# A change to a kernel

A Trainium2 kernel in raw Bass. Each change is traced through the code before it is run; then its result is given, and at the end why.

## The inputs

From the reference program:

~~~python
kernel_name = 'mk_adj_resnorm_d1_adj_r2_4fe635'
_drawn_inputs = setup_inputs
def setup_inputs(seed: int=0):
    np.random.seed(seed)
    _w = jnp.asarray
    def _rec_inputs():
        import jax
        import jax.numpy as jnp
        _gk = jax.random.key(seed)
        x = 7.22e-05 + 1 * jax.random.normal(jax.random.fold_in(_gk, 1), (32, 256, 256), jnp.float32)
        _a = jax.random.bernoulli(jax.random.fold_in(_gk, 2), 0.0625, (32, 256, 256))
        _a = jnp.logical_or(_a, jnp.swapaxes(_a, -1, -2))
        _a = jnp.logical_or(_a, jnp.eye(256, dtype=bool))
        _af = _a.astype(jnp.float32)
        _af = _af * jax.random.uniform(jax.random.fold_in(_gk, 3), (32, 256, 256), jnp.float32, 0.05, 1)
        adj = _af
        return (x, adj)
    x, adj = _rec_inputs()
    def _L0_gnn_setup():
        import jax, jax.numpy as jnp
        import numpy as np
        EMBED_DIM = 256
        NUM_HEADS = 8
        HEAD_DIM = EMBED_DIM // NUM_HEADS
        SCALE = HEAD_DIM ** (-0.5)
        B, S = (16, 512)
        key = jax.random.key(seed)
        ks = jax.random.split(key, 12)
        init = lambda k, shape: jax.random.normal(k, shape, dtype=jnp.float32) * EMBED_DIM ** (-0.5)
        return {'x': jax.random.normal(ks[0], (B, S, EMBED_DIM), dtype=jnp.float32), 'adj_matrix': jax.random.uniform(ks[1], (B, S, S), dtype=jnp.float32), 'bond_matrix': jax.random.uniform(ks[2], (B, S, S), dtype=jnp.float32), 'Wq': init(ks[3], (EMBED_DIM, EMBED_DIM)), 'bq': jnp.zeros((EMBED_DIM,), jnp.float32), 'Wk': init(ks[4], (EMBED_DIM, EMBED_DIM)), 'bk': jnp.zeros((EMBED_DIM,), jnp.float32), 'Wv': init(ks[5], (EMBED_DIM, EMBED_DIM)), 'bv': jnp.zeros((EMBED_DIM,), jnp.float32), 'Wo': init(ks[6], (EMBED_DIM, EMBED_DIM)), 'bo': jnp.zeros((EMBED_DIM,), jnp.float32), 'seq_len': S}
    _L0_gnn_all = _L0_gnn_setup()
    _L0_gnn_in = {k: v for k, v in _L0_gnn_all.items() if k in ('Wq', 'bq', 'Wk', 'bk', 'Wv', 'bv', 'Wo', 'bo')}
    del _L0_gnn_all
    return {'x': x, 'adj': adj, 'L0_gnn_Wq': _L0_gnn_in['Wq'], 'L0_gnn_bq': _L0_gnn_in['bq'], 'L0_gnn_Wk': _L0_gnn_in['Wk'], 'L0_gnn_bk': _L0_gnn_in['bk'], 'L0_gnn_Wv': _L0_gnn_in['Wv'], 'L0_gnn_bv': _L0_gnn_in['bv'], 'L0_gnn_Wo': _L0_gnn_in['Wo'], 'L0_gnn_bo': _L0_gnn_in['bo']}
def setup_inputs(seed=0):
    import zlib
    import numpy as np
    out = dict(_drawn_inputs(seed))
    spreads = {'L0_gnn_bq': (0.0, 0.457),
     'L0_gnn_bk': (0.0, 0.57),
     'L0_gnn_bv': (0.0, 0.1),
     'L0_gnn_bo': (0.0, 0.1)}
    factors = {}
    for name, (base, spread) in spreads.items():
        noise = np.random.default_rng([zlib.crc32(name.encode()), seed]).standard_normal(out[name].shape)
        drawn = base * np.exp(spread * noise) if base else spread * noise
        out[name] = jnp.asarray(drawn.astype(out[name].dtype))
    for name, factor in factors.items():
        out[name] = (out[name] * factor).astype(out[name].dtype)
    return out
~~~

## The kernel

This version passes the check below.

~~~python
from contextlib import ExitStack
import concourse.bass as bass
from concourse import mybir
from concourse.alu_op_type import AluOpType as ALU
ACT = mybir.ActivationFunctionType
AXIS = mybir.AxisListType
F32 = mybir.dt.float32
F32R = mybir.dt.float32r
P = 128
B, S, E = 32, 256, 256
H, D = 8, 32
T = S // P
J = P // D
PAIRS = B // 2
EPS = 1e-5
LOWEST = -3.4028234e38
FACTOR = 2.0 * float(D) ** -0.5
RING = 4
TURNED = 12
KQ_SLOTS = {(0, 5): (0, 0), (0, 6): (0, 1), (1, 0): (1, 0), (1, 3): (1, 1),
            (1, 5): (2, 0), (1, 6): (2, 1), (0, 0): (3, 0), (0, 3): (3, 1)}
KQ_CUT_SLOTS = {(0, 7): 0, (1, 4): 1, (1, 7): 2, (0, 4): 3}
X_SLOTS = {(0, 1): 0, (0, 2): 1}
ON_ACT = (0, 4)
TERMS = [(a, b, t) for a, b in ((0, 0), (0, 1), (1, 0)) for t in range(T)]
def build(nc, x, x_t, adj, adj_t, wq, wk, wv, wo, bq, bk, bv, bo, out):
    ctx = ExitStack()
    with ctx:
        def sb(name, shape, dt=F32):
            return ctx.enter_context(nc.sbuf_tensor(name, shape, dt))
        def bank(name):
            return ctx.enter_context(nc.psum_tensor(name, [P, 512], F32))
        def sem(name):
            return ctx.enter_context(nc.semaphore(name))
        xt = sb("xt", [P, T, 2 * S])
        xt_parts = sb("xt_parts", [P, 2, 2, T, 2 * S], F32R)
        xr = sb("xr", [P, 2, 2, T, E])
        adj_rows = sb("adj_rows", [P, 2, 2, T, S])
        w_parts = sb("w_parts", [P, 2, 4, T, E], F32R)
        b_q, b_k, b_v = (sb(f"b_{n}", [P, T]) for n in "qkv")
        b_o = sb("b_o", [1, E])
        bias = sb("bias", [P, E])
        whole = sb("whole", [P, 2, 512])
        parts = sb("parts", [P, 4, T * 512], F32R)
        stack = sb("stack", [P, 2, 2, J, T * 512], F32R)
        v = sb("v", [P, 2, 2, T, E])
        top = sb("top", [P, 2, H, T])
        low_top = sb("low_top", [P, 2, H, T])
        sums = sb("sums", [P, 2, T, H])
        shares = sb("shares", [P, T, H])
        probs = sb("probs", [P, RING, T * S])
        turned_probs = sb("turned_probs", [P, TURNED, T * S])
        wide = sb("wide", [P, T, H, D])
        inverse = sb("inverse", [P, 2 * S])
        context = sb("context", [P, 2 * S])
        ctx_parts = sb("ctx_parts", [P, 2, 2, 2, S], F32R)
        y = sb("y", [P, 2, T, E])
        stats = sb("stats", [P, T, 6])
        mean_var = sb("mean_var", [P, T, 2])
        scale = sb("scale", [P, 4, T])
        result = sb("result", [P, 2, T, E])
        ident = sb("ident", [P, P])
        ones = sb("ones", [1, P])
        w_whole = turned_probs[:, 8:12, :].rearrange("p w (t e) -> p w t e", t=T)
        row_bank = [bank(f"row_bank{n}") for n in range(2)]
        turn_bank = [bank(f"turn_bank{n}") for n in range(2)]
        ctx_bank = bank("ctx_bank")
        inv_bank = bank("inv_bank")
        proj_bank = bank("proj_bank")
        out_bank = bank("out_bank")
        weight_in = [sem(f"weight_in_{n}") for n in "kqvo"]
        biases_in = sem("biases_in")
        x_in, adj_in, stored = (
            [sem(f"{name}{n}") for n in range(2)] for name in ("x_in", "adj_in", "stored"))
        xt_in, xt_high, xt_low = sem("xt_in"), sem("xt_high"), sem("xt_low")
        w_high, w_cut = sem("w_high"), sem("w_cut")
        stacked = [[[sem(f"stacked{n}_{w}_{j}") for j in range(J)] for w in "kq"] for n in range(2)]
        cleared, ident_cleared, ident_ready = sem("cleared"), sem("ident_cleared"), sem("ident_ready")
        bias_made, bias_ready = sem("bias_made"), sem("bias_ready")
        kq_made, kq_out, kq_high, kq_low = sem("kq_made"), sem("kq_out"), sem("kq_high"), sem("kq_low")
        v_made, v_ready = sem("v_made"), sem("v_ready")
        rows_made, rows_used, top_ready = sem("rows_made"), sem("rows_used"), sem("top_ready")
        probs_ready, turned = sem("probs_ready"), sem("turned")
        moved_dve, moved_act = sem("moved_dve"), sem("moved_act")
        shares_ready, widened, inv_made = sem("shares_ready"), sem("widened"), sem("inv_made")
        ctx_made, inverted, ctx_ready = sem("ctx_made"), sem("inverted"), sem("ctx_ready")
        ctx_high, ctx_low = sem("ctx_high"), sem("ctx_low")
        out_made, y_ready, stats_ready, mean_ready = (
            sem("out_made"), sem("y_ready"), sem("stats_ready"), sem("mean_ready"))
        var_added, sd_inverted, scale_ready = sem("var_added"), sem("sd_inverted"), sem("scale_ready")
        x_ready, result_ready = sem("x_ready"), sem("result_ready")
        def flat(tile):
            return tile.rearrange("p a b c -> p (a b c)")
        out_d = out.rearrange("b (t p) e -> b p t e", p=P)
        def wait(eng, what, value):
            if value > 0:
                eng.wait_ge(what, value)
        def head(pair, which, o, b):
            j, t = o // T, o % T
            return stack[:, pair % 2, which, j, t * 512 + b * S:t * 512 + (b + 1) * S]
        def kq_bank(pair, c):
            return (*row_bank, *turn_bank)[c] if pair == 0 else proj_bank
        def wait_moved(eng, g, o):
            if o < 0:
                g, o = g - 1, o + H
            if o in ON_ACT:
                wait(eng, moved_act, len(ON_ACT) * g + ON_ACT.index(o) + 1)
            else:
                wait(eng, moved_dve, (H - len(ON_ACT)) * g + o + 1 - sum(n < o for n in ON_ACT))
        def run_steps(step):
            for g in range(B + 3):
                step(g)
        def is_graph(g):
            return 0 <= g < B
        def is_pair(g):
            return 0 <= g // 2 < PAIRS
        def kq_ahead(g, o):
            return 3 if g % 2 else 4 if o >= 5 else 2
        def parted(a, n):
            order = "p t (c d j) -> p (t c) j d" if n < 2 else "p t (c j d) -> p (t c) j d"
            return w_parts[:, a, n].rearrange(order, c=T, j=J)
        def whole_weights(n):
            return w_whole[:, n].rearrange("p t (c j d) -> p (t c) j d", c=T, j=J)
        def fill(eng, pair, which, j):
            for group in range(J):
                part = group % 2 if which == 0 else group // 2
                eng.dma_start(stack[group::J, pair % 2, which, j, :].bitcast(F32),
                              parts[j::J, 2 * which + part, :].bitcast(F32)
                              ).then_inc(stacked[pair % 2][which][j], 16)
        block = ctx.enter_context(nc.Block())
        @block.sync
        def _(sp):
            sp.dma_start(xt[:].rearrange("p t s -> p (t s)"), x_t[0]).then_inc(xt_in, 16)
            for n, dram in enumerate((wk, wq, wv, wo)):
                sp.dma_start(w_whole[:, n], dram).then_inc(weight_in[n], 16)
                if n == 0:
                    for tile, bias_dram in ((b_k, bk), (b_q, bq)):
                        sp.dma_start(tile[:], bias_dram.rearrange("(j d) t -> d j t", j=J)).then_inc(biases_in, 16)
            for tile, dram in ((b_v, bv), (b_o, bo)):
                sp.dma_start(tile[:], dram).then_inc(biases_in, 16)
            def load_x_t(pair):
                if pair > 0:
                    sp.wait_ge(xt_low, 2 * pair)
                sp.dma_start(xt[:].rearrange("p t s -> p (t s)"), x_t[pair]).then_inc(xt_in, 16)
            def fill_stacks(pair):
                for which in range(2):
                    sp.wait_ge(kq_low, 4 * pair + 2 * which + 2)
                    for j in range(J):
                        if pair > 1:
                            sp.wait_ge(rows_made, 8 * (2 * pair - 3) + 2 * j + 2)
                        if pair > 0 or which == 0 or j >= J // 2:
                            fill(sp, pair, which, j)
            def step(g):
                if g % 2 == 0:
                    return
                if is_pair(g + 5):
                    load_x_t((g + 5) // 2)
                if is_pair(g + 3):
                    fill_stacks((g + 3) // 2)
            load_x_t(1)
            fill_stacks(0)
            load_x_t(2)
            fill_stacks(1)
            run_steps(step)
        @block.tensor
        def _(pe):
            def rows(n, o):
                if o % T == 0:
                    for which in range(2):
                        pe.wait_ge(stacked[(n // 2) % 2][which][o // T],
                                   (n // 4) * (J * 16) + J * 16)
                wait(pe, rows_used, 8 * n + o - 1)
                if n == 0 and o == 0:
                    pe.wait_ge(kq_out, 4)
                q, key = head(n // 2, 1, o, n % 2), head(n // 2, 0, o, n % 2)
                for t in range(T):
                    last = nc.tensor.matmul(row_bank[o % 2][:, t * S:(t + 1) * S], q[:, t * P:(t + 1) * P], key,
                                            start=(t == 0), stop=True, skip_group_check=True)
                last.then_inc(rows_made, 1)
            def turn_probs(g, o):
                pe.wait_ge(probs_ready, 8 * g + o + 1)
                if g == 0 and o == 0:
                    pe.wait_ge(ident_ready, 1)
                wait_moved(pe, g, o - 2)
                for t in range(T):
                    for c in range(T):
                        last = nc.tensor.transpose(turn_bank[o % 2][:, c * S + t * P:c * S + (t + 1) * P],
                                                   probs[:, o % RING, t * S + c * P:t * S + (c + 1) * P], ident[:])
                last.then_inc(turned, 1)
            def project_kq(pair, c, half_):
                if c == 0:
                    pe.wait_ge((xt_high, xt_low)[half_], 2 * pair + 2)
                if half_ == 0:
                    if pair == 0:
                        if c in (0, 2):
                            pe.wait_ge(w_high, c // 2 + 1)
                    else:
                        pe.wait_ge(kq_out, 4 * pair + c)
                features = slice((c % 2) * P, (c % 2 + 1) * P)
                terms = len(TERMS) // 2
                for n, (b, a, t) in enumerate(TERMS[half_ * terms:(half_ + 1) * terms]):
                    if pair == 0 and c in (0, 2) and half_ == 0 and n == 2:
                        pe.wait_ge(w_cut, c // 2 + 1)
                    last = nc.tensor.matmul(kq_bank(pair, c)[:], w_parts[:, a, c // 2, t, features],
                                            xt_parts[:, pair % 2, b, t, :], start=(half_ == 0 and n == 0),
                                            stop=(half_ == 1 and n == terms - 1), skip_group_check=True)
                if half_ == 1:
                    last.then_inc(kq_made, 1)
            def project_v(n):
                if n == 0:
                    pe.wait_ge(w_cut, 3)
                    pe.wait_ge(bias_ready, 1)
                wait(pe, y_ready, n - 3)
                wait(pe, v_ready, n)
                for tile in range(T):
                    nodes = slice((n % 2) * S + tile * P, (n % 2) * S + (tile + 1) * P)
                    for i, (a, c, t) in enumerate(TERMS):
                        last = nc.tensor.matmul(out_bank[:, tile * E:(tile + 1) * E],
                                                xt_parts[:, (n // 2) % 2, a, t, nodes],
                                                w_parts[:, c, 2, t, :], start=(tile == 0 and i == 0),
                                                stop=(i == len(TERMS) - 1), skip_group_check=True)
                last.then_inc(v_made, 1)
            def turn_shares(g):
                pe.wait_ge(widened, g + 1)
                wait(pe, inverted, g)
                for half_ in range(2):
                    for t in range(T):
                        last = nc.tensor.transpose(inv_bank[:, half_ * S + t * P:half_ * S + (t + 1) * P],
                                                   wide[:, t, J * half_:J * (half_ + 1), :].rearrange("p h d -> p (h d)"),
                                                   ident[:])
                last.then_inc(inv_made, 1)
            def weigh_v(g):
                pe.wait_ge(v_ready, g + 1)
                wait(pe, ctx_ready, g)
                for o in (H - 1, *ON_ACT):
                    wait_moved(pe, g, o)
                for half_ in range(2):
                    for t in range(T):
                        for o in range(J * half_, J * half_ + J):
                            c = D * (o % J)
                            last = nc.tensor.matmul(ctx_bank[c:c + D, half_ * S:(half_ + 1) * S],
                                                    v[:, (g // 2) % 2, g % 2, t, o * D:(o + 1) * D],
                                                    turned_probs[:, (H * g + o) % TURNED, t * S:(t + 1) * S], start=(t == 0),
                                                    stop=(t == T - 1), tile_position=(0, c), skip_group_check=True)
                last.then_inc(ctx_made, 1)
            def project_out(g):
                pe.wait_ge(ctx_low, g + 1)
                pe.wait_ge(v_ready, min(g + 4, B))
                wait(pe, y_ready, g)
                for n in range(T):
                    nodes = slice(n * P, (n + 1) * P)
                    for i, (a, b, f) in enumerate(TERMS):
                        last = nc.tensor.matmul(out_bank[:, n * E:(n + 1) * E], ctx_parts[:, g % 2, a, f, nodes],
                                                w_parts[:, b, 3, f, :], start=(n == 0 and i == 0),
                                                stop=(i == len(TERMS) - 1), skip_group_check=True)
                last.then_inc(out_made, 1)
            def make_bias():
                pe.wait_ge(cleared, 1)
                pe.wait_ge(biases_in, 4 * 16)
                pe.wait_ge(weight_in[3], 16)
                nc.tensor.matmul(out_bank[:, 0:E], ones[0:1, :], b_o[:], start=True, stop=False)
                for f in range(T):
                    last = nc.tensor.matmul(out_bank[:, 0:E], b_v[:, f:f + 1].to_broadcast([P, P]),
                                            w_whole[:, 3, f, :], start=False, stop=(f == T - 1))
                last.then_inc(bias_made, 1)
            for c in range(4):
                for half_ in range(2):
                    project_kq(0, c, half_)
            make_bias()
            for half_ in range(2):
                project_kq(1, 0, half_)
            project_v(0)
            rows(0, 0)
            rows(0, 1)
            for half_ in range(2):
                project_kq(1, 1, half_)
            rows(0, 2)
            rows(0, 3)
            project_v(1)
            for half_ in range(2):
                project_kq(1, 2, half_)
            def step(g):
                for o in range(H):
                    if is_graph(g):
                        turn_probs(g, o)
                    if o < 4 and is_graph(g):
                        rows(g, o + 4)
                    if o >= 4 and is_graph(g + 1):
                        rows(g + 1, o - 4)
                    if (g % 2, o) in KQ_SLOTS:
                        ahead = kq_ahead(g, o)
                        if is_pair(g + ahead):
                            project_kq((g + ahead) // 2, *KQ_SLOTS[g % 2, o])
                    if o == 1 and is_graph(g - 1):
                        weigh_v(g - 1)
                    if o == 2 and is_graph(g - 1):
                        turn_shares(g - 1)
                    if o == 4 and is_graph(g + 2):
                        project_v(g + 2)
                    if o == 7 and is_graph(g - 1):
                        project_out(g - 1)
            run_steps(step)
        @block.vector
        def _(dve):
            def reduce_rows(n, o):
                if o == 0:
                    dve.wait_ge(adj_in[(n // 2) % 2], (n // 4) * 16 + 16)
                wait(dve, turned, 8 * n + o - RING + 1)
                dve.wait_ge(rows_made, 8 * n + o + 1)
                for t in range(T):
                    last = nc.vector.tensor_tensor_reduce(
                        probs[:, o % RING, t * S:(t + 1) * S], row_bank[o % 2][:, t * S:(t + 1) * S],
                        adj_rows[:, (n // 2) % 2, n % 2, t, :], FACTOR, LOWEST, ALU.mult, ALU.max,
                        top[:, n % 2, o, t:t + 1])
                last.then_inc(rows_used, 1)
            def lower_top(n, o):
                dve.wait_ge(rows_used, 8 * n + o + 1)
                nc.vector.tensor_reduce(low_top[:, n % 2, o, :], top[:, n % 2, o, :].unsqueeze(2), AXIS.X, ALU.max,
                                        negate=True).then_inc(top_ready, 1)
            def move_turned(g, o):
                dve.wait_ge(turned, 8 * g + o + 1)
                wait(dve, ctx_made, (H * g + o - TURNED) // H + 1)
                nc.vector.tensor_copy(turned_probs[:, (H * g + o) % TURNED, :], turn_bank[o % 2][:]).then_inc(moved_dve, 1)
            def divide(g):
                dve.wait_ge(probs_ready, H * g + H)
                wait(dve, widened, g)
                nc.vector.reciprocal(shares[:], sums[:, g % 2]).then_inc(shares_ready, 1)
            def scale_context(g):
                dve.wait_ge(ctx_made, g + 1)
                dve.wait_ge(inverted, g + 1)
                wait(dve, ctx_low, g)
                nc.vector.tensor_tensor(context[:], ctx_bank[:], inverse[:], ALU.mult).then_inc(ctx_ready, 1)
            def add_residual(g):
                dve.wait_ge(out_made, g + 1)
                dve.wait_ge(x_ready, g + 1)
                wait(dve, result_ready, g - 1)
                nc.vector.tensor_tensor(y[:, g % 2].rearrange("p t e -> p (t e)"), out_bank[:],
                                        xr[:, (g // 2) % 2, g % 2].rearrange("p t e -> p (t e)"),
                                        ALU.add).then_inc(y_ready, 1)
            def row_stats(g, t):
                dve.wait_ge(y_ready, g + 1)
                nc.vector.bn_stats(stats[:, t, :], y[:, g % 2, t, :]).then_inc(stats_ready, 1)
            def aggregate(g):
                dve.wait_ge(stats_ready, T * (g + 1))
                wait(dve, scale_ready, g)
                for t in range(T):
                    last = nc.vector.bn_aggr(mean_var[:, t, :], stats[:, t, :])
                last.then_inc(mean_ready, 1)
            nc.vector.memset(scale[:, 1, :], -0.5)
            nc.vector.memset(ones[:], 1.0).then_inc(cleared, 1)
            for t in range(T):
                dve.wait_ge(xt_high, t + 1)
                nc.vector.tensor_tensor(xt_parts[:, 0, 1, t, :], xt[:, t, :], xt_parts[:, 0, 0, t, :].bitcast(F32),
                                        ALU.subtract).then_inc(xt_low, 1)
            for n in range(4):
                dve.wait_ge(w_high, n + 1)
                nc.vector.tensor_tensor(parted(1, n), whole_weights(n), parted(0, n).bitcast(F32),
                                        ALU.subtract).then_inc(w_cut, 1)
            dve.wait_ge(bias_made, 1)
            nc.vector.tensor_copy(bias[:], out_bank[:, 0:E]).then_inc(bias_ready, 1)
            for o in range(3):
                reduce_rows(0, o)
                lower_top(0, o)
            def step(g):
                for o in range(H):
                    if o < 5 and is_graph(g):
                        reduce_rows(g, o + 3)
                    if o >= 5 and is_graph(g + 1):
                        reduce_rows(g + 1, o - 5)
                    if is_graph(g) and o not in ON_ACT:
                        move_turned(g, o)
                    if o < 5 and is_graph(g):
                        lower_top(g, o + 3)
                    if o >= 5 and is_graph(g + 1):
                        lower_top(g + 1, o - 5)
                    if o == 0 and is_graph(g - 2):
                        add_residual(g - 2)
                    if o in (1, 2) and is_graph(g - 2):
                        row_stats(g - 2, o - 1)
                    if o == 3 and is_graph(g - 2):
                        aggregate(g - 2)
                    if o == 4 and is_graph(g - 1):
                        scale_context(g - 1)
                    if o == 6 and is_graph(g):
                        divide(g)
            run_steps(step)
        @block.scalar
        def _(act):
            def load_masks(pair):
                wait(act, rows_used, 16 * (pair - 1))
                act.dma_start(flat(adj_rows[:, pair % 2]), adj[pair]).then_inc(adj_in[pair % 2], 16)
            def load_x(pair):
                wait(act, y_ready, 2 * (pair - 1))
                act.dma_start(flat(xr[:, pair % 2]), x[pair]).then_inc(x_in[pair % 2], 16)
            def exp(n, o):
                act.wait_ge(top_ready, 8 * n + o + 1)
                for t in range(T):
                    tile = probs[:, o % RING, t * S:(t + 1) * S]
                    last = nc.scalar.activation(tile, tile, ACT.Exp, bias=low_top[:, n % 2, o, t:t + 1],
                                                accum_out=sums[:, n % 2, t, o:o + 1])
                last.then_inc(probs_ready, 1)
            def move_turned(g, o):
                act.wait_ge(turned, 8 * g + o + 1)
                wait(act, ctx_made, (H * g + o - TURNED) // H + 1)
                if g == 1:
                    act.wait_ge(bias_ready, 1)
                nc.scalar.copy(turned_probs[:, (H * g + o) % TURNED, :], turn_bank[o % 2][:]).then_inc(moved_act, 1)
            def copy_inverse(g):
                act.wait_ge(inv_made, g + 1)
                wait(act, ctx_ready, g)
                nc.scalar.copy(inverse[:], inv_bank[:]).then_inc(inverted, 1)
            def cut_x(pair, t):
                if t == 0:
                    act.wait_ge(xt_in, 16 * pair + 16)
                    wait(act, v_made, 2 * pair - 2)
                nc.scalar.copy(xt_parts[:, pair % 2, 0, t, :], xt[:, t, :]).then_inc(xt_high, 1)
            def read_kq(pair, c):
                act.wait_ge(kq_made, 4 * pair + c + 1)
                wait(act, kq_low, 4 * pair + c - 1)
                if pair == 0 and c == 0:
                    act.wait_ge(biases_in, 4 * 16)
                b = (b_k if c < 2 else b_q)[:, c % 2:c % 2 + 1]
                nc.scalar.activation(whole[:, c % 2, :], kq_bank(pair, c)[:], ACT.Identity, bias=b).then_inc(kq_out, 1)
            def copy_v(n):
                act.wait_ge(v_made, n + 1)
                nc.scalar.copy(v[:, (n // 2) % 2, n % 2].rearrange("p t e -> p (t e)"),
                               out_bank[:]).then_inc(v_ready, 1)
            def store(g):
                act.wait_ge(result_ready, g + 1)
                act.dma_start(out_d[g], result[:, g % 2]).then_inc(stored[g % 2], 16)
            for n in range(2):
                act.sem_inc(stored[n], 16)
            nc.scalar.preload_act_table_set("natural_log_exp_and_others")
            for t in range(T):
                cut_x(0, t)
            for n in range(4):
                act.wait_ge(weight_in[n], 16)
                nc.scalar.copy(parted(0, n), whole_weights(n)).then_inc(w_high, 1)
            load_masks(0)
            for c in range(4):
                read_kq(0, c)
                act.wait_ge(kq_out, c + 1)
                nc.scalar.copy(parts[:, 2 * (c // 2), (c % 2) * 512:(c % 2 + 1) * 512],
                               whole[:, c % 2, :]).then_inc(kq_high, 1)
            for t in range(T):
                cut_x(1, t)
            act.wait_ge(kq_low, 4)
            for j in range(J // 2):
                fill(act, 0, 1, j)
            read_kq(1, 0)
            copy_v(0)
            exp(0, 0)
            exp(0, 1)
            read_kq(1, 1)
            copy_v(1)
            read_kq(1, 2)
            def step(g):
                for o in range(H):
                    if o < 6 and is_graph(g):
                        exp(g, o + 2)
                    if o >= 6 and is_graph(g + 1):
                        exp(g + 1, o - 6)
                    if is_graph(g) and o in ON_ACT:
                        move_turned(g, o)
                    if o == 1 and g % 2 == 0 and is_pair(g + 2):
                        load_masks((g + 2) // 2)
                    if o == 2 and g % 2 == 0 and is_pair(g):
                        load_x(g // 2)
                    if (g % 2, o) in KQ_CUT_SLOTS:
                        ahead = kq_ahead(g, o)
                        if is_pair(g + ahead):
                            read_kq((g + ahead) // 2, KQ_CUT_SLOTS[g % 2, o])
                    if o == 3 and is_graph(g - 1):
                        copy_inverse(g - 1)
                    if o == 5 and is_graph(g + 2):
                        copy_v(g + 2)
                    if (g % 2, o) in X_SLOTS and is_pair(g + 4):
                        cut_x((g + 4) // 2, X_SLOTS[g % 2, o])
                    if o == 2 and is_graph(g - 3):
                        store(g - 3)
            run_steps(step)
            for n in range(2):
                act.wait_ge(stored[n], 16 * (B // 2) + 16)
        @block.gpsimd
        def _(pool):
            def cut_kq(pair, c):
                cut = slice((c % 2) * 512, (c % 2 + 1) * 512)
                pool.wait_ge(kq_out, 4 * pair + c + 1)
                if c % 2 == 0:
                    if pair > 0:
                        for j in range(J):
                            pool.wait_ge(stacked[(pair - 1) % 2][c // 2][j], ((pair - 1) // 2 + 1) * (J * 16))
                if pair > 0:
                    nc.gpsimd.tensor_copy(parts[:, 2 * (c // 2), cut], whole[:, c % 2, :]).then_inc(kq_high, 1)
                pool.wait_ge(kq_high, 4 * pair + c + 1)
                nc.gpsimd.tensor_tensor(parts[:, 2 * (c // 2) + 1, cut], whole[:, c % 2, :],
                                        parts[:, 2 * (c // 2), cut].bitcast(F32),
                                        ALU.subtract).then_inc(kq_low, 1)
            def low_x(pair, t):
                pool.wait_ge(xt_high, 2 * pair + t + 1)
                nc.gpsimd.tensor_tensor(xt_parts[:, pair % 2, 1, t, :], xt[:, t, :], xt_parts[:, pair % 2, 0, t, :].bitcast(F32),
                                        ALU.subtract).then_inc(xt_low, 1)
            def spread_shares(g):
                pool.wait_ge(shares_ready, g + 1)
                wait(pool, inv_made, g)
                nc.gpsimd.tensor_copy(wide[:].rearrange("p t h d -> p (t h) d"),
                                      shares[:].rearrange("p t h -> p (t h)").unsqueeze(2).to_broadcast([P, T * H, D])
                                      ).then_inc(widened, 1)
            def cut_context(g):
                high, low = (ctx_parts[:, g % 2, n].rearrange("p f s -> p (f s)") for n in range(2))
                pool.wait_ge(ctx_ready, g + 1)
                wait(pool, out_made, g - 1)
                nc.gpsimd.tensor_copy(high, context[:]).then_inc(ctx_high, 1)
                pool.wait_ge(ctx_high, g + 1)
                nc.gpsimd.tensor_tensor(low, context[:], high.bitcast(F32), ALU.subtract).then_inc(ctx_low, 1)
            def add_bias(pair, b):
                if b == 0:
                    if pair == 0:
                        pool.wait_ge(bias_ready, 1)
                    pool.wait_ge(x_in[pair % 2], (pair // 2) * 16 + 16)
                tile = xr[:, pair % 2, b]
                nc.gpsimd.tensor_tensor(tile, tile, bias[:].unsqueeze(1).to_broadcast([P, T, E]),
                                        ALU.add).then_inc(x_ready, 1)
            def make_scale(g):
                pool.wait_ge(mean_ready, g + 1)
                wait(pool, result_ready, g)
                nc.gpsimd.tensor_scalar(scale[:, 0, :], mean_var[:, :, 1], EPS, 1.0, ALU.add,
                                        ALU.mult).then_inc(var_added, 1)
                pool.wait_ge(var_added, g + 1)
                nc.gpsimd.tensor_tensor(scale[:, 2, :], scale[:, 0, :], scale[:, 1, :],
                                        ALU.pow).then_inc(sd_inverted, 1)
                pool.wait_ge(sd_inverted, 2 * g + 1)
                nc.gpsimd.tensor_tensor(scale[:, 3, :], mean_var[:, :, 0], scale[:, 2, :],
                                        ALU.mult).then_inc(sd_inverted, 1)
                pool.wait_ge(sd_inverted, 2 * g + 2)
                nc.gpsimd.tensor_scalar(scale[:, 3, :], scale[:, 3, :], -1.0, 0.0, ALU.mult,
                                        ALU.add).then_inc(scale_ready, 1)
            def normalise(g):
                pool.wait_ge(scale_ready, g + 1)
                pool.wait_ge(stored[g % 2], g // 2 * 16 + 16)
                for t in range(T):
                    last = nc.gpsimd.tensor_scalar(result[:, g % 2, t, :], y[:, g % 2, t, :], scale[:, 2, t:t + 1],
                                                   scale[:, 3, t:t + 1], ALU.mult, ALU.add)
                last.then_inc(result_ready, 1)
            nc.gpsimd.memset(ident[:], 0.0).then_inc(ident_cleared, 1)
            pool.wait_ge(ident_cleared, 1)
            nc.gpsimd.affine_select(out=ident[:], in_=ident[:], compare_op=ALU.not_equal, fill=1.0, base=0,
                                    pattern=[[-1, P]], channel_multiplier=1).then_inc(ident_ready, 1)
            pool.wait_ge(cleared, 1)
            for c in range(4):
                cut_kq(0, c)
            for t in range(T):
                low_x(1, t)
            for c in range(3):
                cut_kq(1, c)
            def step(g):
                for o in range(H):
                    if o == 7 and is_graph(g):
                        spread_shares(g)
                    if (g % 2, o) in X_SLOTS and is_pair(g + 4):
                        low_x((g + 4) // 2, X_SLOTS[g % 2, o])
                    if o == 2 and is_graph(g - 1):
                        add_bias((g - 1) // 2, (g - 1) % 2)
                    if o == 4 and is_graph(g - 1):
                        cut_context(g - 1)
                    if (g % 2, o) in KQ_CUT_SLOTS:
                        ahead = kq_ahead(g, o)
                        if is_pair(g + ahead):
                            cut_kq((g + ahead) // 2, KQ_CUT_SLOTS[g % 2, o])
                    if o == 5 and is_graph(g - 2):
                        make_scale(g - 2)
                        normalise(g - 2)
            run_steps(step)
def kernel(x, adj, L0_gnn_Wq, L0_gnn_bq, L0_gnn_Wk, L0_gnn_bk, L0_gnn_Wv, L0_gnn_bv, L0_gnn_Wo, L0_gnn_bo):
    import numpy as np
    import concourse.bacc as bacc
    from concourse.bass_utils import run_bass_kernel_spmd
    def rows_in(w):
        return np.ascontiguousarray(w.transpose().reshape(T, P, -1).transpose(1, 0, 2))
    def by_tile(w):
        return w.reshape(J, T, D, -1).transpose(1, 0, 2, 3).reshape(w.shape)
    def pairs(a, order):
        a = a.reshape(PAIRS, 2, T, P, -1).transpose((0, 3, 1, 2, 4) if order == "b t" else (0, 3, 2, 1, 4))
        return np.ascontiguousarray(a.reshape(PAIRS, P, -1))
    x, adj = np.asarray(x), np.asarray(adj)
    wq, wk, wv, wo = (np.asarray(w) for w in (L0_gnn_Wq, L0_gnn_Wk, L0_gnn_Wv, L0_gnn_Wo))
    bq, bk, bv, bo = (np.asarray(b) for b in (L0_gnn_bq, L0_gnn_bk, L0_gnn_bv, L0_gnn_bo))
    data = {
        "x": pairs(x, "b t"),
        "x_t": pairs(x.transpose(0, 2, 1), "t b"),
        "adj": pairs(adj, "b t"),
        "adj_t": pairs(adj.transpose(0, 2, 1), "b t"),
        "wq": rows_in(by_tile(wq)),
        "wk": rows_in(by_tile(wk)),
        "wv": rows_in(wv),
        "wo": rows_in(wo),
        "bq": np.ascontiguousarray(by_tile(bq).reshape(T, P).transpose()),
        "bk": np.ascontiguousarray(by_tile(bk).reshape(T, P).transpose()),
        "bv": np.ascontiguousarray(bv.reshape(T, P).transpose()),
        "bo": bo.reshape(1, E),
    }
    nc = bacc.Bacc("TRN2", target_bir_lowering=False, num_devices=1)
    args = [nc.dram_tensor(f"in_{n}", a.shape, F32, kind="ExternalInput").ap() for n, a in data.items()]
    out = nc.dram_tensor("out", (B, S, E), F32, kind="ExternalOutput").ap()
    build(nc, *args, out)
    r = run_bass_kernel_spmd(nc, [{f"in_{n}": a for n, a in data.items()}], core_ids=[0])
    return r.results[0]["out"]
~~~

## The check

Each version is built for the chip and then run in the instruction-level simulator with its race detector on. The run must end, and the outputs must be finite and agree with the reference within bounds. A version can fail by a data race, a semaphore race, a deadlock, NaN or inf, wrong values, a read of memory that it has not written, or a refusal by the build. The simulator fills memory that was never written with NaN and refuses most reads of bytes that still belong to an earlier tile.

## Change 1, to the kernel above

~~~diff
--- before.py
+++ after.py
@@ -21,7 +21,8 @@
             (1, 5): (2, 0), (1, 6): (2, 1), (0, 0): (3, 0), (0, 3): (3, 1)}
 KQ_CUT_SLOTS = {(0, 7): 0, (1, 4): 1, (1, 7): 2, (0, 4): 3}
 X_SLOTS = {(0, 1): 0, (0, 2): 1}
-ON_ACT = (0, 4)
+ON_ACT = {g: (0, 4) for g in range(B)} | {B - 4: (0, 3, 6), B - 3: (0, 3, 6), B - 2: (0, 2, 4, 6), B - 1: (0, 2, 4, 6)}
+LAST = B - 1
 TERMS = [(a, b, t) for a, b in ((0, 0), (0, 1), (1, 0)) for t in range(T)]
 def build(nc, x, x_t, adj, adj_t, wq, wk, wv, wo, bq, bk, bv, bo, out):
     ctx = ExitStack()
@@ -58,6 +59,7 @@
         stats = sb("stats", [P, T, 6])
         mean_var = sb("mean_var", [P, T, 2])
         scale = sb("scale", [P, 4, T])
+        last_scale = sb("last_scale", [P, 2, T])
         result = sb("result", [P, 2, T, E])
         ident = sb("ident", [P, P])
         ones = sb("ones", [1, P])
@@ -89,6 +91,10 @@
             sem("out_made"), sem("y_ready"), sem("stats_ready"), sem("mean_ready"))
         var_added, sd_inverted, scale_ready = sem("var_added"), sem("sd_inverted"), sem("scale_ready")
         x_ready, result_ready = sem("x_ready"), sem("result_ready")
+        last_weighed, last_ctx, last_high, last_low = (
+            sem("last_weighed"), sem("last_ctx"), sem("last_high"), sem("last_low"))
+        last_out, last_y, last_stats, last_mean = sem("last_out"), sem("last_y"), sem("last_stats"), sem("last_mean")
+        last_var, last_sd, last_result, last_stored = sem("last_var"), sem("last_sd"), sem("last_result"), sem("last_stored")
         def flat(tile):
             return tile.rearrange("p a b c -> p (a b c)")
         out_d = out.rearrange("b (t p) e -> b p t e", p=P)
@@ -103,10 +109,14 @@
         def wait_moved(eng, g, o):
             if o < 0:
                 g, o = g - 1, o + H
-            if o in ON_ACT:
-                wait(eng, moved_act, len(ON_ACT) * g + ON_ACT.index(o) + 1)
+            if g < 0:
+                return
+            on_act = ON_ACT[g]
+            act_before = sum(len(ON_ACT[n]) for n in range(g))
+            if o in on_act:
+                wait(eng, moved_act, act_before + on_act.index(o) + 1)
             else:
-                wait(eng, moved_dve, (H - len(ON_ACT)) * g + o + 1 - sum(n < o for n in ON_ACT))
+                wait(eng, moved_dve, H * g - act_before + o + 1 - sum(n < o for n in on_act))
         def run_steps(step):
             for g in range(B + 3):
                 step(g)
@@ -162,6 +172,10 @@
             load_x_t(2)
             fill_stacks(1)
             run_steps(step)
+            for t in range(T):
+                sp.wait_ge(last_result, t + 1)
+                sp.dma_start(out_d[LAST][:, t], result[:, LAST % 2, t]).then_inc(last_stored, 16)
+            sp.wait_ge(last_stored, T * 16)
         @block.tensor
         def _(pe):
             def rows(n, o):
@@ -232,7 +246,7 @@
             def weigh_v(g):
                 pe.wait_ge(v_ready, g + 1)
                 wait(pe, ctx_ready, g)
-                for o in (H - 1, *ON_ACT):
+                for o in (H - 1, *ON_ACT[g]):
                     wait_moved(pe, g, o)
                 for half_ in range(2):
                     for t in range(T):
@@ -242,6 +256,8 @@
                                                     v[:, (g // 2) % 2, g % 2, t, o * D:(o + 1) * D],
                                                     turned_probs[:, (H * g + o) % TURNED, t * S:(t + 1) * S], start=(t == 0),
                                                     stop=(t == T - 1), tile_position=(0, c), skip_group_check=True)
+                    if g == LAST and half_ == 0:
+                        last.then_inc(last_weighed, 1)
                 last.then_inc(ctx_made, 1)
             def project_out(g):
                 pe.wait_ge(ctx_low, g + 1)
@@ -254,6 +270,18 @@
                                                 w_parts[:, b, 3, f, :], start=(n == 0 and i == 0),
                                                 stop=(i == len(TERMS) - 1), skip_group_check=True)
                 last.then_inc(out_made, 1)
+            def project_last():
+                pe.wait_ge(y_ready, LAST)
+                for f in range(T):
+                    for n in range(T):
+                        for a, b in ((0, 0), (0, 1), (1, 0)):
+                            pe.wait_ge((last_high, last_low)[a], f + 1)
+                            last = nc.tensor.matmul(out_bank[:, n * E:(n + 1) * E],
+                                                    ctx_parts[:, LAST % 2, a, f, n * P:(n + 1) * P], w_parts[:, b, 3, f, :],
+                                                    start=(f == 0 and n == 0 and a == 0 and b == 0),
+                                                    stop=(f == T - 1 and a == 1), skip_group_check=True)
+                        if f == T - 1:
+                            last.then_inc(last_out, 1)
             def make_bias():
                 pe.wait_ge(cleared, 1)
                 pe.wait_ge(biases_in, 4 * 16)
@@ -291,14 +319,19 @@
                         ahead = kq_ahead(g, o)
                         if is_pair(g + ahead):
                             project_kq((g + ahead) // 2, *KQ_SLOTS[g % 2, o])
+                    if o == 1 and g - 1 == LAST:
+                        turn_shares(g - 1)
                     if o == 1 and is_graph(g - 1):
                         weigh_v(g - 1)
-                    if o == 2 and is_graph(g - 1):
+                    if o == 2 and is_graph(g - 1) and g - 1 != LAST:
                         turn_shares(g - 1)
                     if o == 4 and is_graph(g + 2):
                         project_v(g + 2)
                     if o == 7 and is_graph(g - 1):
-                        project_out(g - 1)
+                        if g - 1 == LAST:
+                            project_last()
+                        else:
+                            project_out(g - 1)
             run_steps(step)
         @block.vector
         def _(dve):
@@ -346,6 +379,42 @@
                 for t in range(T):
                     last = nc.vector.bn_aggr(mean_var[:, t, :], stats[:, t, :])
                 last.then_inc(mean_ready, 1)
+            def scale_last(half_):
+                if half_ == 0:
+                    dve.wait_ge(last_weighed, 1)
+                    dve.wait_ge(inverted, LAST + 1)
+                    dve.wait_ge(ctx_low, LAST)
+                else:
+                    dve.wait_ge(ctx_made, LAST + 1)
+                part = slice(half_ * S, (half_ + 1) * S)
+                nc.vector.tensor_tensor(context[:, part], ctx_bank[:, part], inverse[:, part], ALU.mult).then_inc(last_ctx, 1)
+            def low_last(half_):
+                dve.wait_ge(last_high, half_ + 1)
+                nc.vector.tensor_tensor(ctx_parts[:, LAST % 2, 1, half_, :], context[:, half_ * S:(half_ + 1) * S],
+                                        ctx_parts[:, LAST % 2, 0, half_, :].bitcast(F32), ALU.subtract).then_inc(last_low, 1)
+            def add_last(t):
+                dve.wait_ge(last_out, t + 1)
+                if t == 0:
+                    dve.wait_ge(x_ready, LAST + 1)
+                    dve.wait_ge(result_ready, LAST - 1)
+                nc.vector.tensor_tensor(y[:, LAST % 2, t, :], out_bank[:, t * E:(t + 1) * E],
+                                        xr[:, (LAST // 2) % 2, LAST % 2, t, :], ALU.add).then_inc(last_y, 1)
+            def stats_last(t):
+                dve.wait_ge(last_y, t + 1)
+                nc.vector.bn_stats(stats[:, t, :], y[:, LAST % 2, t, :]).then_inc(last_stats, 1)
+            def aggregate_last(t):
+                dve.wait_ge(last_stats, t + 1)
+                if t == 0:
+                    dve.wait_ge(scale_ready, LAST)
+                nc.vector.bn_aggr(mean_var[:, t, :], stats[:, t, :]).then_inc(last_mean, 1)
+            def normalise_last():
+                dve.wait_ge(last_mean, T)
+                nc.vector.tensor_scalar(last_scale[:, 0, :], mean_var[:, :, 1], EPS, None, ALU.add).then_inc(last_var, 1)
+                dve.wait_ge(last_sd, 1)
+                dve.wait_ge(stored[LAST % 2], LAST // 2 * 16 + 16)
+                for t in range(T):
+                    nc.vector.tensor_scalar(result[:, LAST % 2, t, :], y[:, LAST % 2, t, :], mean_var[:, t, 0:1],
+                                            last_scale[:, 1, t:t + 1], ALU.subtract, ALU.mult).then_inc(last_result, 1)
             nc.vector.memset(scale[:, 1, :], -0.5)
             nc.vector.memset(ones[:], 1.0).then_inc(cleared, 1)
             for t in range(T):
@@ -367,23 +436,33 @@
                         reduce_rows(g, o + 3)
                     if o >= 5 and is_graph(g + 1):
                         reduce_rows(g + 1, o - 5)
-                    if is_graph(g) and o not in ON_ACT:
+                    if is_graph(g) and o not in ON_ACT[g]:
                         move_turned(g, o)
                     if o < 5 and is_graph(g):
                         lower_top(g, o + 3)
                     if o >= 5 and is_graph(g + 1):
                         lower_top(g + 1, o - 5)
-                    if o == 0 and is_graph(g - 2):
+                    if o == 0 and 0 <= g - 2 < LAST:
                         add_residual(g - 2)
-                    if o in (1, 2) and is_graph(g - 2):
+                    if o in (1, 2) and 0 <= g - 2 < LAST:
                         row_stats(g - 2, o - 1)
-                    if o == 3 and is_graph(g - 2):
+                    if o == 3 and 0 <= g - 2 < LAST:
                         aggregate(g - 2)
-                    if o == 4 and is_graph(g - 1):
+                    if o == 4 and 0 <= g - 1 < LAST:
                         scale_context(g - 1)
                     if o == 6 and is_graph(g):
                         divide(g)
             run_steps(step)
+            for half_ in range(2):
+                scale_last(half_)
+            for half_ in range(2):
+                low_last(half_)
+            for t in range(T):
+                add_last(t)
+                stats_last(t)
+            for t in range(T):
+                aggregate_last(t)
+            normalise_last()
         @block.scalar
         def _(act):
             def load_masks(pair):
@@ -425,6 +504,12 @@
                 act.wait_ge(v_made, n + 1)
                 nc.scalar.copy(v[:, (n // 2) % 2, n % 2].rearrange("p t e -> p (t e)"),
                                out_bank[:]).then_inc(v_ready, 1)
+            def high_last(half_):
+                act.wait_ge(last_ctx, half_ + 1)
+                if half_ == 0:
+                    act.wait_ge(out_made, LAST - 1)
+                nc.scalar.copy(ctx_parts[:, LAST % 2, 0, half_, :], context[:, half_ * S:(half_ + 1) * S]
+                               ).then_inc(last_high, 1)
             def store(g):
                 act.wait_ge(result_ready, g + 1)
                 act.dma_start(out_d[g], result[:, g % 2]).then_inc(stored[g % 2], 16)
@@ -460,7 +545,7 @@
                         exp(g, o + 2)
                     if o >= 6 and is_graph(g + 1):
                         exp(g + 1, o - 6)
-                    if is_graph(g) and o in ON_ACT:
+                    if is_graph(g) and o in ON_ACT[g]:
                         move_turned(g, o)
                     if o == 1 and g % 2 == 0 and is_pair(g + 2):
                         load_masks((g + 2) // 2)
@@ -476,11 +561,14 @@
                         copy_v(g + 2)
                     if (g % 2, o) in X_SLOTS and is_pair(g + 4):
                         cut_x((g + 4) // 2, X_SLOTS[g % 2, o])
-                    if o == 2 and is_graph(g - 3):
+                    if o == 4 and g - 1 == LAST:
+                        for half_ in range(2):
+                            high_last(half_)
+                    if o == 2 and 0 <= g - 3 < LAST:
                         store(g - 3)
             run_steps(step)
             for n in range(2):
-                act.wait_ge(stored[n], 16 * (B // 2) + 16)
+                act.wait_ge(stored[n], 16 * (B // 2 - (n == LAST % 2)) + 16)
         @block.gpsimd
         def _(pool):
             def cut_kq(pair, c):
@@ -542,6 +630,10 @@
                     last = nc.gpsimd.tensor_scalar(result[:, g % 2, t, :], y[:, g % 2, t, :], scale[:, 2, t:t + 1],
                                                    scale[:, 3, t:t + 1], ALU.mult, ALU.add)
                 last.then_inc(result_ready, 1)
+            def invert_last():
+                pool.wait_ge(last_var, 1)
+                nc.gpsimd.tensor_tensor(last_scale[:, 1, :], last_scale[:, 0, :], scale[:, 1, :],
+                                        ALU.pow).then_inc(last_sd, 1)
             nc.gpsimd.memset(ident[:], 0.0).then_inc(ident_cleared, 1)
             pool.wait_ge(ident_cleared, 1)
             nc.gpsimd.affine_select(out=ident[:], in_=ident[:], compare_op=ALU.not_equal, fill=1.0, base=0,
@@ -555,22 +647,23 @@
                 cut_kq(1, c)
             def step(g):
                 for o in range(H):
-                    if o == 7 and is_graph(g):
+                    if o == (5 if g == LAST else 7) and is_graph(g):
                         spread_shares(g)
                     if (g % 2, o) in X_SLOTS and is_pair(g + 4):
                         low_x((g + 4) // 2, X_SLOTS[g % 2, o])
                     if o == 2 and is_graph(g - 1):
                         add_bias((g - 1) // 2, (g - 1) % 2)
-                    if o == 4 and is_graph(g - 1):
+                    if o == 4 and 0 <= g - 1 < LAST:
                         cut_context(g - 1)
                     if (g % 2, o) in KQ_CUT_SLOTS:
                         ahead = kq_ahead(g, o)
                         if is_pair(g + ahead):
                             cut_kq((g + ahead) // 2, KQ_CUT_SLOTS[g % 2, o])
-                    if o == 5 and is_graph(g - 2):
+                    if o == 5 and 0 <= g - 2 < LAST:
                         make_scale(g - 2)
                         normalise(g - 2)
             run_steps(step)
+            invert_last()
 def kernel(x, adj, L0_gnn_Wq, L0_gnn_bq, L0_gnn_Wk, L0_gnn_bk, L0_gnn_Wv, L0_gnn_bv, L0_gnn_Wo, L0_gnn_bo):
     import numpy as np
     import concourse.bacc as bacc
~~~

### Trace

1. The hunks in order.
- `ON_ACT` becomes a per-graph table and `LAST = 31` is added.
- `last_scale` adds 16 bytes per partition, and 12 semaphores are added.
- `wait_moved` sums the per-graph counts.
- SP stores graph 31 in two halves.
- `weigh_v` increments `last_weighed` after half 0 of `ctx_bank`.
- `project_last` writes `out_bank` and increments `last_out` once per `n`.
- `turn_shares(31)` moves before `weigh_v(31)`.
- DVE gains `scale_last`, `low_last`, `add_last`, `stats_last`, `aggregate_last` and `normalise_last`. The ordinary stages stop at graph 30.
- ACT gains `high_last`, and its final `stored` waits change.
- Pool gains `invert_last`, and `spread_shares(31)` moves to o=5.

2. Move counts. For g=0, `turn_probs(0,0)` asks for g=-1 and returns; nothing precedes it. For g=28, o=3, `act_before` is 56 and the wait is 56+1+1 = 58. ACT has then moved 56 earlier tiles plus o=0 and o=3. For g=31, `act_before` is 56+3+3+4 = 66. The o=7 wait on DVE is 248-66+8-4 = 186, and DVE's total is 256-70 = 186. The counts agree, and each semaphore has one incrementing engine.

3. Can the new ACT moves close a cycle? `move_turned(28,3)` follows `exp(28,5)` on ACT. `turn_probs(28,5)` waits for that move, but it already needs `exp(28,5)`. Moving tile 3 needs `turn_probs(28,3)`, which needs DVE's move of tile 1. For tile 6 the earlier ACT work is `exp(g+1,0)`, which the consumer `turn_probs(g+1,0)` needs anyway. Slot reuse at g=30, o=4 waits for `ctx_made` (244-12)//8+1 = 30, from `weigh_v(29)` at PE step 30, o=1. No cycle appears.

4. Does `spread_shares(31)` at o=5 block Pool for ever? It waits for `shares_ready` 32, from `divide(31)` at DVE step 31, o=6. Before that, DVE needs `result_ready` 28 in `add_residual(29)` and `scale_ready` 29 in `aggregate(29)`. Pool supplied both by step 30. `wide` is free at `inv_made` 31, from PE step 31, o=2. The wait ends.

5. Order of the tail. PE step 32 runs `turn_shares(31)`, then `weigh_v(31)`, then `project_last`. ACT runs `store(29)`, `copy_inverse(31)`, then `high_last`. DVE's `scale_last(0)` waits for `inverted` 32, which precedes `high_last` on ACT. Pool's `normalise(29)`, needed by `store(29)`, follows `spread_shares(31)`, already shown to finish. There is no deadlock here.

6. SBUF reuse. `context` was last read by `cut_context(30)`, closed by `dve.wait_ge(ctx_low, LAST)`. `ctx_parts[:, 1]` was last read by `project_out(29)`, closed by `act.wait_ge(out_made, LAST - 1)`; `low_last` inherits that through `last_high`. `y[:, 1]` was read by `normalise(29)`, closed by `result_ready` 30. `mean_var` is closed by `scale_ready` 31. `result[:, 1]` is closed by `stored[1]` at 15*16+16 = 256, which is `store(29)`. ACT's final wait on `stored[1]` is also 16*15+16 = 256, matching 15 odd stores and the initial 16.

7. Same-engine reads on DVE. `stats_last` waits for `last_y`, `aggregate_last` for `last_stats`, and `normalise_last` for `last_mean` and `last_sd`. `low_last` reads `context` after DVE's own write, ordered through `last_ctx`, ACT and `last_high`. `last_scale[:, 0]` is written before `last_var`, and Pool writes `[:, 1]` before `last_sd`. The formula (y-mean)*(var+eps)^-0.5 matches the earlier one. Two SP stores share `last_stored`, but only the full 32 is awaited.

8. Accumulation bits in `project_last`. The single `start` is at f=0, n=0, a=b=0 and clears the bank. The first n=1 matmul finds its columns' bits clear and overwrites; f=1 then adds to both column ranges. The values are right. `y_ready` 31 covers the earlier `add_residual(30)` read.

9. Who touches `ctx_bank` after half 0? PE runs `if g == LAST and half_ == 0: last.then_inc(last_weighed, 1)` and goes on to eight matmuls into `ctx_bank[c:c + D, 256:512]`, across all four quadrants. DVE, after `last_weighed` 1, `inverted` 32 and `ctx_low` 31, reads `ctx_bank[:, 0:256]`. Can anything hold DVE until half 1 ends? `ctx_made` 32 is awaited only in the `else` branch for half 1. `inverted` 32 needs `inv_made` 32, which PE raised before `weigh_v(31)`. `ctx_low` is older. So nothing orders the DVE read against half 1's writes.

10. The columns are disjoint, but the bank is one: `bank()` allocates [P, 512] fp32, which is 2 KiB. The Trainium skill's PSUM page says a TensorE write and a VectorE read in the same bank and quadrant at once raise a collision even at disjoint columns, with wrong data for the reader. It says to guard by bank and quadrant, not by address.

11. The same question for `out_bank`. After f=1, n=0, PE increments `last_out` to 1 and immediately runs three matmuls into `out_bank[:, 256:512]`. Their `last_high` and `last_low` waits at 2 were already met for n=0. DVE's `add_last(0)` waits for `last_out` 1, `x_ready` 32 and `result_ready` 30, then reads `out_bank[:, 0:256]`. No wait covers n=1. This overlap can be direct: DVE may be idle at `last_out` while PE still streams into the bank.

12. Could the earlier schedule already share a bank this way? `rows` increments after both t halves; `turn_probs`, `turn_shares`, `project_v` and `project_out` increment after the whole bank. Their readers free it with one semaphore before the next write. The two per-half signals are thus the only unguarded bank sharing found.

13. Remaining items. `last_scale` is 16 bytes, and the semaphore total stays below the 256 on the core, of which some are reserved. The DVE operands are SBUF, or one PSUM tensor with one SBUF tensor, which is legal. `out_d[LAST][:, t]` is [P, E] on both sides. Nothing unwritten is read.

14. Weighing: waits, counts, values and buffer reuse all close. The open fault is `scale_last(0)` reading `ctx_bank` while half 1 is written, met first, followed by `add_last(0)` against n=1 in `out_bank`. The byte ranges are disjoint, so a purely byte-wise detector would not object; a check that includes bank conflicts would. The forecast is a PSUM bank conflict.

Verdict before the run: it fails with a data race (chance of passing: 36 in 100).

### Result

The version failed with a data race.

~~~text
PsumBankConflict: PSUM bank conflict (core 0): DVE READ(ctx_bank) and the earlier PE WRITE(ctx_bank) both use PSUM bank 4, partitions 0-31, and nothing orders them: the earlier instruction is PE instruction #3316 and engine DVE is only synchronized with PE instructions through #3311.
Prior Instruction I-5563 :  PE Matmult out=[dt.float32@ctx_bank_set+256:[[512, 32], [1, 256]]] in=[dt.float32@turned_probs_set+256:[[6144, 128], [1, 256]], dt.float32@v_set+1920:[[2048, 128], [1, 32]]] start_tensor_calc=False stop_tensor_calc=True tile_size=(128, 32) tile_position=(0, 0) 
Current Instruction I-8313 : DVE TensorTensor wait:S[ctx_low]>=31 out=[dt.float32@context_set:[[512, 128], [1, 256]]] in=[dt.float32@ctx_bank_set:[[512, 128], [1, 256]], dt.float32@inverse_set:[[512, 128], [1, 256]]] op=AluOpType.mult  update:S[last_ctx]++1
~~~

## Trying a fix

Steps 9 and 10 found this fault: `scale_last(0)` reads `ctx_bank` columns 0-255 (DVE, I-8313) against half 1's matmul at columns 256-511 (PE #3316, I-5563). Both halves must be complete before the read. Step 11's `out_bank` twin, `add_last(0)`, needs both `last_out` increments.

~~~diff
--- before.py
+++ after.py
@@ -92,6 +92,5 @@
         var_added, sd_inverted, scale_ready = sem("var_added"), sem("sd_inverted"), sem("scale_ready")
         x_ready, result_ready = sem("x_ready"), sem("result_ready")
-        last_weighed, last_ctx, last_high, last_low = (
-            sem("last_weighed"), sem("last_ctx"), sem("last_high"), sem("last_low"))
+        last_ctx, last_high, last_low = sem("last_ctx"), sem("last_high"), sem("last_low")
         last_out, last_y, last_stats, last_mean = sem("last_out"), sem("last_y"), sem("last_stats"), sem("last_mean")
         last_var, last_sd, last_result, last_stored = sem("last_var"), sem("last_sd"), sem("last_result"), sem("last_stored")
@@ -257,6 +256,4 @@
                                                     turned_probs[:, (H * g + o) % TURNED, t * S:(t + 1) * S], start=(t == 0),
                                                     stop=(t == T - 1), tile_position=(0, c), skip_group_check=True)
-                    if g == LAST and half_ == 0:
-                        last.then_inc(last_weighed, 1)
                 last.then_inc(ctx_made, 1)
             def project_out(g):
@@ -382,9 +379,7 @@
             def scale_last(half_):
                 if half_ == 0:
-                    dve.wait_ge(last_weighed, 1)
+                    dve.wait_ge(ctx_made, LAST + 1)
                     dve.wait_ge(inverted, LAST + 1)
                     dve.wait_ge(ctx_low, LAST)
-                else:
-                    dve.wait_ge(ctx_made, LAST + 1)
                 part = slice(half_ * S, (half_ + 1) * S)
                 nc.vector.tensor_tensor(context[:, part], ctx_bank[:, part], inverse[:, part], ALU.mult).then_inc(last_ctx, 1)
@@ -394,5 +389,5 @@
                                         ctx_parts[:, LAST % 2, 0, half_, :].bitcast(F32), ALU.subtract).then_inc(last_low, 1)
             def add_last(t):
-                dve.wait_ge(last_out, t + 1)
+                dve.wait_ge(last_out, T)
                 if t == 0:
                     dve.wait_ge(x_ready, LAST + 1)
~~~

`ctx_made` 32 follows the last matmul of `weigh_v(31)`, and `last_out` 2 follows the last matmul of `project_last`, so neither DVE read can meet a PE write in its bank. PE needs neither read to reach those increments, so no cycle arises. The second half of the tail inherits both waits in DVE order. The remaining risk is a fault in the tail stages after the first stop; their counts and buffer reuse recount correctly. Chance of passing: 90 in 100.

The patched version passed the check.

The run confirms the two waits together; the `out_bank` hunk is not proven alone, and the patched version was not run on a chip. The patch cures the fault. It gives up `scale_last(0)` beside half 1 and `add_last(0)` beside the last n=1 matmuls; writing the two halves to different banks could keep both, but all eight banks are already allocated, so an idle one would have to be reused. "PE needs neither read to reach those increments" is false for `last_out`: `project_last` needs `last_high`, which follows the `ctx_bank` read. There is still no cycle, because that read waits for `ctx_made` 32, which PE raises before `project_last`.

## Why change 1 failed

The deciding rule is the bank rule of the Trainium skill's PSUM page: order a TensorE write and a VectorE read by bank and quadrant, not by columns. Before the change, `scale_context` waited for `ctx_made` and `add_residual` for `out_made`, each raised after the whole bank. On a chip, an actual overlap raises `PSUM_COLLISION` and can give the reader wrong data, so the fault is real there (not run).

The trace in hindsight. The forecast of failure was right. Step 9 decided it, with step 10 supplying the bank rule.

The result settles step 14's doubt: the check objects to a shared bank although the columns are disjoint. It does not settle step 11, since the run stopped at `ctx_bank` first. By the code that second fault was real: nothing ordered `add_last(0)` against the n=1 matmuls. The patched version closes it with the wait for `last_out` at `T`, which is 2.

To carry over. When a completion signal is split so that a reader may start on half a PSUM bank, check that the writer leaves the quadrants of that bank that the read covers alone until the read is done; disjoint columns do not help.
